# A change to a kernel

A Trainium2 kernel in Tile. Each change is traced through the code before it is run; then its result is given, and at the end why.

## The inputs

From the reference program:

~~~python
kernel_name = 'mk_seq_preln_d2_jaxref_r8_b7c2e4'
~~~

The reference program's inputs, by name, type and shape:

~~~text
L0_attn_x: float32 [8, 1024, 128]
L0_attn_Wq: float32 [256, 128]
L0_attn_Wkv_down: float32 [64, 128]
L0_attn_Wk_up: float32 [256, 64]
L0_attn_Wv_up: float32 [256, 64]
L0_attn_Wo: float32 [128, 256]
L0_ffn_gate_w: float32 [14, 128]
L0_ffn_w1: float32 [14, 128, 256]
L0_ffn_b1: float32 [14, 256]
L0_ffn_w2: float32 [14, 256, 128]
L0_ffn_b2: float32 [14, 128]
L1_attn_Wq: float32 [128, 128]
L1_attn_Wk: float32 [128, 128]
L1_attn_Wv: float32 [128, 128]
L1_attn_Wo: float32 [128, 128]
L1_ffn_router_w: float32 [8, 128]
L1_ffn_W1: float32 [8, 128, 512]
L1_ffn_b1: float32 [8, 512]
L1_ffn_W2: float32 [8, 512, 128]
L1_ffn_b2: float32 [8, 128]
~~~

## The kernel

This version passes the check below. Parts that the changes do not touch are left out, as marked.

~~~python
from contextlib import ExitStack
from types import SimpleNamespace
import concourse.bass as bass
import concourse.tile as tile
from concourse import mybir
from concourse._compat import with_exitstack
F32 = mybir.dt.float32
BF16 = mybir.dt.bfloat16
U32 = mybir.dt.uint32
AF = mybir.ActivationFunctionType
ALU = mybir.AluOpType
AX = mybir.AxisListType
PSUM = bass.MemoryType.PSUM
P = 128
NB = 8
T = 1024
D = 128
CPB = T // P
NCHUNK = NB * CPB
# ... lines 20 to 26 left out
TW0 = 256
TI0 = TW0 // P
NT0 = 2 * NB * T // TW0 + E0
REG0 = TW0 + CAP0
# ... lines 31 to 33 left out
H1, HD1 = 16, 8
VW = HD1 + 1
SUB = 64
LOW = 3e38
PAIR = 2
NPAIR = NCHUNK // PAIR
FEPS = 1e-6
E1, F1 = 8, 512
# ... lines 42 to 44 left out
NOT_AN_EXPERT = 1000.0
BLK = 512
CPK = BLK // P
NBLK = NB * T // BLK
NT1 = NB * T // TW0 + E1
ROWS1 = E1 * REG0 + TW0
RW1 = 2 * D + 1
L_W1, L_W2, L_B1, L_B2 = 0, F1, F1 + K1 * D, F1 + K1 * D + K1
L_END = L_B2 + D
C_ID, C_CAUS, C_LOW, C_BD, C_HM, C_I14, C_I8, C_SCAN = 0, 128, 264, 392, 536, 540, 554, 562
# ... lines 55 to 59 left out
C_END = C_TOK + NCHUNK
# ... lines 61 to 66 left out
):
    nc = tc.nc
    keep = ctx.enter_context(tc.tile_pool(name="keep", bufs=1))
    stat = ctx.enter_context(tc.tile_pool(name="stat", bufs=2))
# ... lines 71 to 75 left out
    cst = keep.tile([P, C_END], F32, name="cst")
    nc.scalar.dma_start(out=cst, in_=consts)
    ident = cst[:, C_ID:C_ID + P]
    causal = cst[:, C_CAUS:C_CAUS + SUB]
    below = cst[:, C_LOW:C_LOW + P]
# ... lines 81 to 84 left out
    ones = keep.tile([P, P], F32, name="ones")
# ... lines 86 to 88 left out
    xT = [None] * NB
    mvs = [keep.tile([P, CPB, 2], F32, name=f"mv{b}", tag=f"mv{b}") for b in range(NB)]
    rstds = [keep.tile([P, CPB], F32, name=f"rs{b}", tag=f"rs{b}") for b in range(NB)]
    def probabilities(b, w_sb, ne, psum, ptag):
        lg = psum.tile([P, CPB, ne], F32, name="lg", tag=ptag)
        for c in range(CPB):
            nc.tensor.matmul(
                lg[:, c, :], lhsT=xT[b][:, c * P:(c + 1) * P], rhs=w_sb, start=True, stop=True
            )
        shape = [P, CPB, ne]
        mx = stat.tile([P, CPB], F32, name="mx")
        nc.vector.tensor_reduce(mx, lg, AX.X, ALU.max)
        pr = stat.tile(shape, F32, name="pr", tag=f"pr{ne}")
        nc.vector.tensor_tensor(pr, lg, mx.unsqueeze(2).to_broadcast(shape), ALU.subtract)
        nc.scalar.activation(pr, pr, AF.Exp)
        sm = stat.tile([P, CPB], F32, name="sm")
        nc.vector.tensor_reduce(sm, pr, AX.X, ALU.add)
        nc.vector.reciprocal(sm, sm)
        nc.vector.tensor_tensor(pr, pr, sm.unsqueeze(2).to_broadcast(shape), ALU.mult)
        return pr
    def first_of_largest(pr, ne, indices, oh, fi):
        shape = [P, CPB, ne]
        pm = stat.tile([P, CPB], F32, name="pm")
        nc.vector.tensor_reduce(pm, pr, AX.X, ALU.max)
        cand = stat.tile(shape, F32, name="cand", tag=f"cand{ne}")
        nc.vector.tensor_tensor(cand, pr, pm.unsqueeze(2).to_broadcast(shape), ALU.is_equal)
        nc.vector.scalar_tensor_tensor(
            cand, cand, -NOT_AN_EXPERT, indices.unsqueeze(1).to_broadcast(shape), ALU.mult, ALU.add
        )
        nc.vector.tensor_reduce(fi, cand, AX.X, ALU.min)
        nc.vector.tensor_tensor(oh, cand, fi.unsqueeze(2).to_broadcast(shape), ALU.is_equal)
        return pm
# ... lines 121 to 129 left out
        tiles = tab.tile([P, ne], F32, name="tiles")
# ... lines 131 to 160 left out
        held = {}
# ... lines 162 to 173 left out
    dram = ctx.enter_context(tc.tile_pool(name="dram", bufs=1, space=bass.MemoryType.DRAM))
# ... lines 175 to 184 left out
    with ExitStack() as ph:
        wts = ph.enter_context(tc.tile_pool(name="a_w", bufs=1))
        work = ph.enter_context(tc.tile_pool(name="a_work", bufs=2))
        stat0 = ph.enter_context(tc.tile_pool(name="a_stat", bufs=2))
# ... lines 189 to 200 left out
        wq_sb = wts.tile([P, 2 * P], F32, name="wq_sb")
# ... lines 202 to 210 left out
        def load_rest():
# ... lines 212 to 214 left out
            nil = work.tile([P, TI0 * D], F32, name="nil", tag="nums", bufs=1)
# ... lines 216 to 229 left out
        def bank(shape=(P, BLK), name="big"):
            return big.tile(list(shape), F32, name=name, tag="big")
        class Norm:
            def __init__(self, b, c0, n, xn, xt):
                self.b, self.c0, self.n, self.xn, self.xt = b, c0, n, xn, xt
                self.off = stat0.tile([P, n], F32, name=f"off{n}", bufs=3)
                self.st = stat0.tile([P, n, 6], F32, name=f"bnst{n}", bufs=2)
# ... lines 237 to 241 left out
            def power(self):
                cs = slice(self.c0, self.c0 + self.n)
# ... lines 244 to 246 left out
            def offset(self):
                cs = slice(self.c0, self.c0 + self.n)
                nc.vector.scalar_tensor_tensor(
                    self.off, mvs[self.b][:, cs, 0], -1.0, rstds[self.b][:, cs], ALU.mult, ALU.mult
                )
# ... lines 252 to 314 left out
        def spread_rows():
# ... lines 316 to 324 left out
            for i in range(3):
                for h in range(4):
                    row = 32 * h + i
# ... lines 328 to 343 left out
        def weigh(n, qb, kc, e, den, half=None):
# ... lines 345 to 349 left out
            for h in range(4):
                c0 = (4 * g + h) * HD0
# ... lines 352 to 356 left out
        def settle(n, qb, pieces):
# ... lines 358 to 360 left out
            out_b, top = outs[b, 0], tops.pop(0)
# ... lines 362 to 376 left out
        moving = []
# ... lines 378 to 380 left out
        class Finish:
            def __init__(self, b, c0, n):
                self.b, self.c0, self.n = b, c0, n
                self.shape = [P, n, E0]
                self.flat = "p c e -> p (c e)"
            def project(self, i, n=CPK):
                b, c0 = self.b, self.c0 + i
# ... lines 388 to 397 left out
            def norm(self):
                b = self.b
                if (b, 1) not in outs:
                    outs[b, 1] = work.tile([P, CPB, D], F32, name="xn2", bufs=2)
                    xT[b] = work.tile([P, T], F32, name="xT")
                self.xn = outs[b, 1]
                return Norm(b, self.c0, self.n, self.xn, xT[b])
            def tile(self, name, shape=None, **kw):
                return stat0.tile([P, CPB, *(shape or self.shape)[2:]], F32, name=name, **kw)[:, :self.n]
            def logits(self):
                lg = bank(self.shape, "lg")
                for j in range(self.n):
                    c = self.c0 + j
                    nc.tensor.matmul(
                        lg[:, j, :], lhsT=xT[self.b][:, c * P:(c + 1) * P], rhs=gate_sb, start=True, stop=True
                    )
                mx = self.tile("mx", [P, self.n])
                nc.vector.tensor_reduce(mx, lg, AX.X, ALU.max)
                self.pr = self.tile("pr")
                nc.vector.tensor_tensor(
                    self.pr, lg, mx.unsqueeze(2).to_broadcast(self.shape), ALU.subtract
                )
            def exponentials(self):
                nc.scalar.activation(self.pr, self.pr, AF.Exp)
            def softmax(self):
                sm = self.tile("sm", [P, self.n])
                nc.vector.tensor_reduce(sm, self.pr, AX.X, ALU.add)
                nc.vector.reciprocal(sm, sm)
                nc.vector.tensor_tensor(
                    self.pr, self.pr, sm.unsqueeze(2).to_broadcast(self.shape), ALU.mult
                )
            def candidates(self, pr):
                pm = self.tile("pm", [P, self.n], bufs=4)
                nc.vector.tensor_reduce(pm, pr, AX.X, ALU.max)
                cand = self.tile("cand")
# ... lines 433 to 438 left out
            def choose(self, k, cand):
                fi = chosen[:, k, self.b, self.c0:self.c0 + self.n]
                nc.vector.tensor_reduce(fi, cand, AX.X, ALU.min)
                oh = self.tile(f"oh{k}_", bufs=2 - k)
                nc.vector.tensor_tensor(oh, cand, fi.unsqueeze(2).to_broadcast(self.shape), ALU.is_equal)
                return oh
            def first(self):
                self.p1, self.cand = self.candidates(self.pr)
# ... lines 447 to 462 left out
            def count(self):
                n = self.n
                both, ahead = (
                    stat0.tile([P, E0, CPB + 1], F32, name=name, bufs=1) for name in ("both", "ahead")
                )
                if n < CPB:
                    nc.vector.memset(both, 0.0)
                nc.vector.tensor_copy(both[:, :, 0], counts)
                nc.vector.tensor_tensor(
                    both[:, :, 1:n + 1].rearrange("p e c -> p c e"), self.oh1, self.oh2, ALU.add
                )
                flat = "p e c -> p (e c)"
                nc.vector.tensor_tensor_scan(
                    ahead.rearrange(flat), restart.rearrange(flat), both.rearrange(flat), 0.0, ALU.mult, ALU.add
                )
                nc.vector.tensor_copy(counts, ahead[:, :, CPB])
                self.both, self.ahead = both[:, :, 1:n + 1], ahead[:, :, :n]
            def rank(self):
                ps = bank([P, E0, self.n], "rk")
                nc.tensor.matmul(
                    ps.rearrange("p e c -> p (e c)"), lhsT=below, rhs=self.both, start=True, stop=False
                )
                nc.tensor.matmul(
                    ps.rearrange("p e c -> p (e c)"), lhsT=ones, rhs=self.ahead, start=False, stop=True
                )
                self.picks = []
                for oh in (self.oh1, self.oh2):
                    pick = self.tile("cand")
                    nc.vector.tensor_tensor(pick, ps.rearrange("p e c -> p c e"), oh, ALU.mult)
                    self.picks.append(pick)
            def places(self):
                n, b, c0 = self.n, self.b, self.c0
                at = stat0.tile([P, 2, CPB], U32, name="at")
                for k in range(2):
                    mine = ranks[:, k, b, c0:c0 + n]
                    nc.vector.tensor_reduce(mine, self.picks[k], AX.X, ALU.add)
                    to = self.tile("to", [P, n])
                    nc.vector.scalar_tensor_tensor(
                        to, chosen[:, k, b, c0:c0 + n], float(REG0), mine, ALU.mult, ALU.add
                    )
                    nc.vector.tensor_scalar(at[:, k, :n], to, float(TW0), None, ALU.add)
                xn = self.xn
                def move(j, k):
                    ins = nc.gpsimd.indirect_dma_start(
                        out=rows_in, out_offset=bass.IndirectOffsetOnAxis(ap=at[:, k, j:j + 1], axis=0),
                        in_=xn[:, c0 + j, :], in_offset=None,
                    )
                    tc.declare_no_dep(ins.ins, group="rows_in", reason="rows are distinct")
                    tc.add_to_no_dep_group("rows_in", ins.ins)
                    tc.keep_in_program_order(ins)
                moving.extend(lambda j=j, k=k: move(j, k) for j in range(n) for k in range(2))
# ... lines 514 to 528 left out
        xT[0] = work.tile([P, T], F32, name="xT")
# ... lines 530 to 557 left out
        def at(h, f, *args):
# ... lines 559 to 568 left out
        def start_norm(b, norms):
            xn = work.tile([P, CPB, D], F32, name="xn", bufs=1)
            xT[b] = work.tile([P, T], F32, name="xT")
            norms.append(Norm(b, 0, CPB, xn, xT[b]))
        def prepare(b):
            h0, norm = 64 * (b - 1), []
            at(h0, start_norm, b, norm)
            normalised(h0, norm, (0, 2, 4, 6), 6, 10, (11, 12, 13, 14), (13, 16))
            for i, h in enumerate((17, 20)):
                at(h0 + h, latent, b, i)
            for (of_k, i), h in zip(((True, 0), (False, 0), (True, 1), (False, 1)), (24, 25, 28, 29)):
                at(h0 + h, project, 2 * b, of_k, i)
            for i, h in enumerate((32, 33, 36, 37)):
                at(h0 + h, values, b, i)
            h1 = h0 + (64 if b < NB - 1 else 48)
            for (of_k, i), h in zip(((True, 0), (False, 0), (True, 1), (False, 1)), (0, 1, 4, 5)):
                at(h1 + h, project, 2 * b + 1, of_k, i)
# ... lines 586 to 611 left out
        for n, qb in blocks:
            for kc in range(CPB):
                for hp in range(2):
# ... lines 615 to 637 left out
                    if kc % 2 == 1 and hp == 1:
                        for i in range(4):
                            if not quiet:
                                pinned(nc.gpsimd.tensor_tensor, first[:, i, :], first[:, i, :], e[:, i, :], ALU.add)
                            else:
                                nc.vector.tensor_tensor(first[:, i, :], first[:, i, :], e[:, i, :], ALU.add)
                    if hp == 1:
                        weighing = (n, qb, kc, e)
                        if kc % 2 == 0:
                            first = e
                        else:
                            summing = (n, qb, kc, first)
                    if moving and (quiet or h % 4 == 2):
                        moving.pop(0)()
# ... lines 652 to 655 left out
                    for piece in todo.pop(h):
# ... lines 657 to 661 left out
        f = Finish(NB - 1, CPK, CPK)
        norm = f.norm()
        s = work.tile([P, BLK], F32, name="dens", bufs=1)
        num, den = (vds.pop((n, qb, d)) for d in (False, True))
        for i in range(CPK + 1):
            if i < CPK:
                cols = slice(i * P, (i + 1) * P)
                nc.vector.reciprocal(s[:, cols], den[:, cols])
                nc.vector.tensor_tensor(
                    outs[NB - 1, 0][:, n % 2, qb * BLK + i * P:qb * BLK + (i + 1) * P], num[:, cols], s[:, cols],
                    ALU.mult,
                )
            if i:
                f.project(i - 1, 1)
                norm.stats(i - 1, 1)
        norm.power()
        norm.offset()
        for i in range(0, CPK, 2):
            norm.scaled(i, shared=True)
        norm.turned(0)
        for piece in f.choice():
# ... lines 683 to 688 stand in the diff
        px = ph.enter_context(tc.tile_pool(name="b_px", bufs=2, space=PSUM, reuse_waits="tile"))
        ph_ps = ph.enter_context(tc.tile_pool(name="b_ph", bufs=4, space=PSUM, reuse_waits="tile"))
        py_ps = ph.enter_context(tc.tile_pool(name="b_py", bufs=2, space=PSUM, reuse_waits="tile"))
        tables0 = expert_tables(tab, px, "px", counts, E0, NT0)
        row_of = looked_up(tables0.row_j, NT0, mybir.EngineType.SP, E0 * REG0)
        expert_of = looked_up(tables0.exp_j, NT0, mybir.EngineType.DVE, E0 - 1)
        def fetch(j):
            r = row_of(j)
            t = work.tile([P, TI0, D], F32, name="xr", bufs=6)
            nc.sync.dma_start(
                out=t, in_=rows_in[bass.ds(r, TW0), :].rearrange("(p i) d -> p i d", i=TI0)
            )
            return t
        def stage(j):
            e = expert_of(j)
            t = work.tile([P, 1, B_END], F32, name="wt", bufs=3)
            nc.vector.tensor_copy(t, blob[:, bass.ds(e, 1), :])
            return t[:, 0, :]
        def turn(t):
            ps = px.tile([P, TI0, P], F32, name="px")
            for i in range(TI0):
                nc.tensor.transpose(ps[:, i, :], t[:, i, :], ident)
            xt = work.tile([P, TW0], F32, name="xt", bufs=3)
            nc.vector.tensor_copy(xt, ps.rearrange("p i t -> p (i t)"))
            return xt
        def hidden0(w, xt):
            g = work.tile([P, K0, TW0], F32, name="g", bufs=3)
            for k in range(K0):
                ps = ph_ps.tile([P, TW0], F32, name="ph")
# ... lines 718 to 722 left out
        def output0(j, t, w, g):
            ps = py_ps.tile([P, TI0, D], F32, name="py")
            for i in range(TI0):
# ... lines 726 to 730 left out
            y = work.tile([P, TI0, D], F32, name="y", bufs=4)
            nc.vector.tensor_tensor(
                y, ps, w[:, B_B2:B_B2 + D].unsqueeze(1).to_broadcast([P, TI0, D]), ALU.add
            )
            nc.vector.tensor_tensor(y, y, t, ALU.add)
            nc.gpsimd.dma_start(
                out=rows_out[j * TW0:(j + 1) * TW0, :].rearrange("(p i) d -> p i d", i=TI0), in_=y
            )
        with tc.manual_schedule(
            engines={mybir.EngineType.PE, mybir.EngineType.DVE, mybir.EngineType.SP}
        ):
            made, ahead = [], [fetch(j) for j in range(4)]
            t = ahead.pop(0)
            ready = [(t, stage(0), turn(t))]
            for j in range(NT0):
                if j + 4 < NT0:
                    ahead.append(fetch(j + 4))
                if ahead:
                    t = ahead.pop(0)
                    ready.append((t, stage(j + 1), turn(t)))
                t, w, xt = ready.pop(0)
# ... lines 752 to 757 stand in the diff
            for k in range(2):
                pick = work.tile(shape, F32, name="pick")
                nc.vector.tensor_tensor(
                    pick, chosen[:, k, b, :].unsqueeze(2).to_broadcast(shape),
                    cst[:, C_J:C_J + E0].unsqueeze(1).to_broadcast(shape), ALU.is_equal,
                )
                nc.vector.tensor_tensor(pick, pick, tables0.base.unsqueeze(1).to_broadcast(shape), ALU.mult)
                to = work.tile([P, CPB], F32, name="to")
                nc.vector.tensor_reduce(to, pick, AX.X, ALU.add)
# ... lines 767 to 781 stand in the diff
        pk = ph.enter_context(tc.tile_pool(name="c_pk", bufs=1, space=PSUM))
        pm = ph.enter_context(tc.tile_pool(name="c_pm", bufs=3, space=PSUM))
# ... lines 784 to 824 stand in the diff
        states, oTs, os_, atts, rows, xT2s = ({} for _ in range(6))
        def at_pair(p):
            b, i = divmod(p, PPB)
            return b, slice(PAIR * i, PAIR * i + PAIR)
        def tokens_of(p):
            b, cs = at_pair(p)
            return rows[b][:, cs, D:2 * D]
        def stats(p):
            x1 = tokens_of(p)
            st = stat1.tile([P, PAIR, 6], F32, name="bnst1")
            mv = stat1.tile([P, PAIR, 2], F32, name="mv1", bufs=6)
            for i in range(PAIR):
                nc.vector.bn_stats(st[:, i, :], x1[:, i, :])
                nc.vector.bn_aggr(mv[:, i, :], st[:, i, :])
            ve = stat1.tile([P, PAIR], F32, name="ve1")
            nc.vector.tensor_scalar(ve, mv[:, :, 1], LN_EPS, None, ALU.add)
            rs = stat1.tile([P, PAIR], F32, name="rs1", bufs=6)
            tc.keep_in_program_order(nc.gpsimd.tensor_tensor(rs, ve, mhalf[:, :PAIR], ALU.pow))
            norms[p] = mv, rs
        def offset(p):
            mv, rs = norms[p]
            off = stat1.tile([P, PAIR], F32, name="off", bufs=4)
            nc.vector.scalar_tensor_tensor(off, mv[:, :, 0], -1.0, rs, ALU.mult, ALU.mult)
            norms[p] = off, rs
        def normalise(dst, p):
            off, rs = norms.pop(p)
# ... lines 851 to 853 left out
                    dst[:, i, :], x1[:, i, :], AF.Identity, bias=off[:, i:i + 1], scale=rs[:, i:i + 1]
                )
        def gather(p):
            b, cs = at_pair(p)
            gots[p] = got = work.tile([P, PAIR, 2, D], F32, name="got", bufs=3)
            for i in range(PAIR):
                for k in range(2):
                    tc.keep_in_program_order(nc.gpsimd.indirect_dma_start(
                        out=got[:, i, k, :], out_offset=None, in_=rows_out,
                        in_offset=bass.IndirectOffsetOnAxis(
                            ap=found[:, b, k, cs.start + i:cs.start + i + 1], axis=0
                        ),
                    ))
# ... lines 867 to 873 stand in the diff
            accs[p] = work.tile([P, PAIR, D], F32, name="acc")
            for i in range(PAIR):
                c = cs.start + i
                nc.scalar.mul(accs[p][:, i, :], gots[p][:, i, 0, :], shares[:, 0, b, c:c + 1])
        def combine(p, i):
            b, cs = at_pair(p)
            acc, c = accs[p], cs.start + i
            nc.vector.scalar_tensor_tensor(
                acc[:, i, :], gots[p][:, i, 1, :], shares[:, 1, b, c:c + 1], acc[:, i, :], ALU.mult, ALU.add
            )
            if i == PAIR - 1:
                nc.vector.tensor_scalar(acc, acc, -100.0, 100.0, ALU.max, ALU.min)
                nc.vector.tensor_tensor(tokens_of(p), xs[b][:, cs, :], acc, ALU.add)
                stats(p)
        def transposed(dst, src):
            tp = pm.tile([P, PAIR, P], F32, name="tp", tag="pm")
            for i in range(PAIR):
                nc.tensor.transpose(tp[:, i, :], src[:, i, :], ident)
            nc.scalar.copy(dst, tp.rearrange("p c t -> p (c t)"))
        def front_norm(p):
            xns[p] = xn = work.tile([P, PAIR, D], F32, name="xn")
            normalise(xn, p)
        def front_transposed(p):
            xTs[p] = xt = work.tile([P, TP], F32, name="xTp", bufs=3)
            transposed(xt, xns.pop(p))
# ... lines 899 to 905 stand in the diff
            for j in range(4):
                nc.scalar.mul(qm[:, j, :], qk[:, 0, :], headmask[:, j:j + 1])
        def keys_values(p):
            ps = pm.tile([P, 2, PAIR, D], F32, name="kv_ps", tag="pm")
            xt = xTs.pop(p)
            for i in range(PAIR):
                cols = slice(i * P, (i + 1) * P)
                nc.tensor.matmul(ps[:, 0, i, :], lhsT=xt[:, cols], rhs=wkv_sb[:, D:], start=True, stop=True)
            for i in range(PAIR):
                cols = slice(i * P, (i + 1) * P)
                nc.tensor.transpose(ps[:, 1, i, :], qks[p][:, 1, cols], ident)
            kks[p] = kk = work.tile([P, PAIR, D], F32, name="kk", bufs=3)
            for s in range(2):
                r = slice(SUB * s, SUB * s + SUB)
                nc.scalar.copy(
                    vas[p % 4][r, :, s, :HD1], ps[r, 0].rearrange("p c (h m) -> p (c h) m", h=H1)
                )
            nc.scalar.copy(kk, ps[:, 1])
        def halves():
            return [(slice(SUB * s, SUB * s + SUB), s) for s in range(2)]
        sums = [None]
        def advance(p, i, s):
            if p % PPB == 0 and i == 0 and s == 0:
                states[p, 0, 0] = no_state
                sums[0] = pk.tile([P, H1 * VW], F32, name="sums")
            if p % PPB == PPB - 1 and i == PAIR - 1 and s == 1:
                return
            r = slice(SUB * s, SUB * s + SUB)
            nc.tensor.matmul(
                sums[0].rearrange("p (h m) -> p h m", h=H1), lhsT=kks[p][r, i, :], rhs=vas[p % 4][r, H1 * i:H1 * i + H1, s, :VW],
                start=p % PPB == 0 and i == 0 and s == 0, stop=True, skip_group_check=True,
            )
            state = work.tile([P, H1 * VW], F32, name="state", bufs=10)
            nc.vector.tensor_tensor(state, sums[0], blockdiag, ALU.mult)
            n = 2 * i + s + 1
            states[p + n // 4, n % 4 // 2, n % 2] = state
        def scores1(p):
            ams[p] = am = work.tile([P, 4, PAIR, 4, SUB], F32, name="am")
            shape = [P, PAIR * 4, SUB]
            flat = "p c h t -> p (c h) t"
            ps = [pa.tile([P, PAIR, 4, SUB], F32, name="a") for g in range(4)]
# ... lines 947 to 999 left out
        def divide(p):
            o = os_.pop(p)
            z = work.tile([P, PAIR * H1], F32, name="z")
            nc.vector.tensor_scalar(z, o.rearrange("p c r g s m -> p (c r g s) m")[:, :, HD1], FEPS, None, ALU.add)
            nc.vector.reciprocal(z, z)
            atts[p] = att = work.tile([P, PAIR, 2, 8, HD1], F32, name="att")
            for i in range(PAIR):
                nc.vector.tensor_tensor(
                    att[:, i].rearrange("p s r m -> p r s m"),
                    o[:, i].rearrange("p r g s m -> p (r g) s m")[:, :, :, :HD1],
                    z[:, H1 * i:H1 * i + H1].rearrange("p (r s) -> p r s", s=2).unsqueeze(3).to_broadcast(
                        [P, 8, 2, HD1]
                    ),
                    ALU.mult,
                )
        def att_transposed(p):
            att = atts[p]
            tp = pm.tile([P, PAIR, P], F32, name="tp", tag="pm")
            for i in range(PAIR):
                nc.tensor.transpose(tp[:, i, :], att[:, i].rearrange("p s r m -> p (s r m)"), ident)
            atts[p] = work.tile([P, PAIR, 2, SUB], F32, name="attT")
            nc.scalar.copy(atts[p], tp.rearrange("p c (l t) -> p c l t", l=2))
        def project_out(p):
            attT = atts.pop(p)
            py = pm.tile([P, PAIR, D], F32, name="py", tag="pm")
            for i in range(PAIR):
                for lo in range(2):
                    for r, s in halves():
                        nc.tensor.matmul(
                            py[r, i, :], lhsT=attT[r, i, lo, :], rhs=wo_sb[r, lo, :],
                            start=lo == 0, stop=lo == 1,
                        )
            nc.vector.tensor_tensor(tokens_of(p), py, tokens_of(p), ALU.add)
            stats(p)
        def back_norm(p):
            b, cs = at_pair(p)
            if p % PPB == 0:
                xT2s[b] = work.tile([P, T], F32, name="xT2", bufs=1)
            normalise(rows[b][:, cs, :D], p)
        def back_transposed(p):
# ... lines 1040 to 1076 stand in the diff
                in_=row[:, c, :], in_offset=None,
            )
# ... lines 1079 to 1088 stand in the diff
        def scatter(n):
# ... lines 1090 to 1128 stand in the diff
    with ExitStack() as ph:
        tab = ph.enter_context(tc.tile_pool(name="d_tab", bufs=1))
        over = tab.tile([1, 1], mybir.dt.int32, name="over")
        with ExitStack() as main:
            work = main.enter_context(tc.tile_pool(name="d_work", bufs=2))
            px = main.enter_context(tc.tile_pool(name="d_px", bufs=2, space=PSUM))
            ph_ps = main.enter_context(tc.tile_pool(name="d_ph", bufs=4, space=PSUM))
            py_ps = main.enter_context(tc.tile_pool(name="d_py", bufs=2, space=PSUM))
            tables = expert_tables(tab, px, "px", counts1, E1, NT1)
            most = tab.tile([1, 1], F32, name="most")
            nc.vector.tensor_reduce(most, tables.tot[0:1, 1:], AX.X, ALU.max)
            nc.vector.tensor_copy(over, most)
            row_of1 = looked_up(tables.row_j, NT1, mybir.EngineType.SP, E1 * REG0)
            expert_of1 = looked_up(tables.exp_j, NT1, mybir.EngineType.DVE, E1 - 1)
            def fetch1(j):
                r = row_of1(j)
                t = work.tile([P, TI0, RW1], F32, name="xr", bufs=6)
                nc.sync.dma_start(
                    out=t.rearrange("p i d -> p (i d)"),
                    in_=rows1[bass.ds(r, TW0), :].rearrange("(p i) d -> p (i d)", i=TI0),
                )
                return t
            def stage1(j):
                e = expert_of1(j)
                t = work.tile([P, 1, L_END], F32, name="wt", bufs=3)
                nc.vector.tensor_copy(t, blob_1[:, bass.ds(e, 1), :])
                return t[:, 0, :]
            def turn1(t):
                ps = px.tile([P, TI0, P], F32, name="px")
                for i in range(TI0):
                    nc.tensor.transpose(ps[:, i, :], t[:, i, :D], ident)
                xt = work.tile([P, TW0], F32, name="xt", bufs=3)
                nc.vector.tensor_copy(xt, ps.rearrange("p i t -> p (i t)"))
                return xt
            def hidden1(w, xt):
                g = work.tile([P, K1, TW0], F32, name="g", bufs=3)
                for k in range(K1):
                    ps = ph_ps.tile([P, TW0], F32, name="ph")
# ... lines 1167 to 1171 left out
            def output1(t, w, g):
                ps = py_ps.tile([P, TI0, D], F32, name="py")
# ... lines 1174 to 1179 left out
                at = work.tile([P, TI0], U32, name="to", bufs=4)
# ... lines 1181 to 1195 left out
            ):
                made, ahead = [], [fetch1(j) for j in range(4)]
# ... lines 1198 to 1214 left out
        with tc.If(crowd > CAP1):
            dropped(tc, nc, SimpleNamespace(
                pv=pv, ones=ones, below=below, scanmask=scanmask, ident=ident, blob_1=blob_1,
# ... lines 1218 to 1220 left out
def dropped(ph, tc, nc, v):
    res = ph.enter_context(tc.tile_pool(name="e_res", bufs=1))
    work = ph.enter_context(tc.tile_pool(name="e_work", bufs=2))
    psum = ph.enter_context(tc.tile_pool(name="e_ps", bufs=2, space=PSUM))
    ones, pv = v.ones, v.pv
# ... lines 1226 to 1231 left out
    def count(t):
        n = work.tile([P, E1], F32, name="n")
        nc.vector.tensor_reduce(n, t, AX.X, ALU.add)
        ps = psum.tile([P, E1], F32, name="pc", tag="pc")
        nc.tensor.matmul(ps, lhsT=ones, rhs=n, start=True, stop=True)
        return ps
    for i in range(STEPS1):
        bit = 0.5 ** i
        cand = work.tile([P, E1], F32, name="candidate")
# ... lines 1241 to 1245 left out
    above = res.tile(full, F32, name="above")
# ... lines 1247 to 1249 left out
    at = res.tile(full, F32, name="at")
    nc.vector.tensor_tensor(at, pv, wide(thr), ALU.is_equal)
    flat = "p e c -> p (e c)"
    before = psum.tile(full, F32, name="pc", tag="pc")
    nc.tensor.matmul(before.rearrange(flat), lhsT=v.below, rhs=at.rearrange(flat), start=True, stop=True)
    total = psum.tile(full, F32, name="pc", tag="pc")
    nc.tensor.matmul(total.rearrange(flat), lhsT=ones, rhs=at.rearrange(flat), start=True, stop=True)
    nc.vector.tensor_copy(cmp, v.scanmask.unsqueeze(1).to_broadcast(full))
    rank = res.tile(full, F32, name="rank")
# ... lines 1259 to 1270 left out
    to = res.tile([P, NCHUNK], F32, name="to_d")
    nc.vector.scalar_tensor_tensor(to, kept, float(NB * T), v.tok, ALU.mult, ALU.add)
    rows = res.tile([P, NCHUNK], U32, name="rows_d")
    nc.vector.tensor_copy(rows, to)
    w = v.blob_1[:, 0, :]
    for blk in range(NBLK):
        row = work.tile([P, CPK, RW1], F32, name="row")
# ... lines 1278 to 1290 left out
            ps = psum.tile([P, BLK], F32, name="ph")
            nc.tensor.matmul(ps, lhsT=w[:, L_W1 + k * P:L_W1 + (k + 1) * P], rhs=xt, start=True, stop=True)
            nc.scalar.activation(g[:, k, :], ps, AF.Relu, bias=w[:, L_B1 + k:L_B1 + k + 1])
        py = psum.tile([P, CPK, D], F32, name="py")
# ... lines 1295 to 1331 left out
def kernel(**inputs):
# ... lines 1333 to 1336 left out
    given = {
# ... lines 1338 to 1361 left out
        "wo1": np.tile(
# ... lines 1363 to 1378 left out
    for name, v in given.items():
        v = np.ascontiguousarray(v)
        arrays[f"in_{name}"] = v
        args.append(nc.dram_tensor(f"in_{name}", v.shape, mybir.dt.from_np(v.dtype), kind="ExternalInput").ap())
    args.append(nc.dram_tensor("out_x", (NB, T, D), F32, kind="ExternalOutput").ap())
# ... lines 1384 to 1387 left out
~~~

## The check

Each version is built for the chip and then run in the instruction-level simulator with its race detector on. The run must end, and the outputs must be finite and agree with the reference within bounds. A version can fail by a data race, a semaphore race, a deadlock, NaN or inf, wrong values, a read of memory that it has not written, or a refusal by the build. The simulator fills memory that was never written with NaN and refuses most reads of bytes that still belong to an earlier tile. Tile gives a tile its slot at its first write; tiles of one tag take their slots in the order in which the code first writes them, while other ready work may be reordered; a deadlock over slots is found when the kernel is built. The race detector takes semaphore waits and drains, with what follows from them, as order. Queue order serves between TensorE's matmuls and transposes, except in the row-tile case below; on another engine it does not order a compute instruction's write after an earlier compute instruction's read, whatever the distance. It also counts as data races, when nothing orders them, two engines on one PSUM bank and 32-partition quadrant, reads included; two matmuls from different row tiles of one tiling mode into one bank and quadrant; and two Pool instructions in which different Q7 cores both read or both write the same 16 partitions, the cores being counted from each operand's start partition. A wait on an engine's compute instruction covers its earlier compute instructions. Most reads of SBUF or PSUM bytes last written under another tensor's name are refused, padding included.

## Change 1, to the kernel above

~~~diff
--- before.py
+++ after.py
@@ -683,6 +683,47 @@
             piece()
         for piece in moving:
             piece()
+    wts1 = ctx.enter_context(tc.tile_pool(name="c_w", bufs=1, side="right"))
+    wq1_sb = wts1.tile([P, D], F32, name="wq1_sb")
+    wkv_sb = wts1.tile([P, 2 * D], F32, name="wkv1_sb")
+    wo_sb = wts1.tile([P, 2, D], F32, name="wo1_sb")
+    router_sb = wts1.tile([P, E1], F32, name="router_sb")
+    low = wts1.tile([SUB, 2, SUB], BF16, name="low")
+    later = wts1.tile([SUB, SUB], BF16, name="later")
+    no_state = wts1.tile([P, H1 * VW], F32, name="no_state")
+    restart1 = wts1.tile([P, E1, CPB + 1], F32, name="restart1")
+    vas = [wts1.tile([P, PAIR * H1, 2, 16], F32, name=f"va{i}") for i in range(4)]
+    nil1 = wts1.tile([P, TI0, RW1], F32, name="nil1")
+    counts1 = keep.tile([P, E1], F32, name="counts1")
+    rows1 = dram.tile([ROWS1, RW1], F32, name="rows1")
+    def load_layer1():
+        nc.sync.dma_start(out=wq1_sb, in_=wq1)
+        nc.sync.dma_start(out=wkv_sb, in_=wkv1)
+        nc.sync.dma_start(out=wo_sb, in_=wo1)
+        nc.sync.dma_start(out=router_sb, in_=router)
+    def make_layer1():
+        for s in range(2):
+            nc.vector.tensor_scalar(low[:, s, :], ident[:SUB, :SUB], -LOW, None, ALU.mult)
+        nc.vector.tensor_scalar(later, causal[:SUB, :], -1.0, 1.0, ALU.mult, ALU.add)
+        nc.gpsimd.memset(nil1, 0.0)
+        nc.gpsimd.memset(nil1[:, :, 2 * D:], float(NB * T))
+        nc.gpsimd.memset(counts1, 0.0)
+        nc.gpsimd.memset(no_state, 0.0)
+        nc.gpsimd.memset(restart1, 1.0)
+        nc.gpsimd.memset(restart1[:, :, 0], 0.0)
+        for va in vas:
+            nc.gpsimd.memset(va, 0.0)
+            for i in range(2):
+                nc.gpsimd.memset(va[SUB * i:SUB * i + SUB, :, i, HD1], 1.0)
+    def store_nil():
+        flat = nil1.rearrange("p i d -> p (i d)")
+        nc.sync.dma_start(
+            out=rows1[:E1 * REG0, :].rearrange("(e r) d -> e r d", e=E1)[:, :TW0, :].rearrange(
+                "e (p i) d -> p e (i d)", i=TI0
+            ),
+            in_=flat.unsqueeze(1).to_broadcast([P, E1, TI0 * RW1]),
+        )
+        nc.sync.dma_start(out=rows1[E1 * REG0:, :].rearrange("(p i) d -> p (i d)", i=TI0), in_=flat)
     with ExitStack() as ph:
         tab = ph.enter_context(tc.tile_pool(name="b_tab", bufs=1, reuse_waits="tile"))
         work = ph.enter_context(tc.tile_pool(name="b_work", bufs=2, reuse_waits="tile"))
@@ -752,6 +793,11 @@
                 made.append((j, t, w, hidden0(w, xt)))
                 if len(made) > 1:
                     output0(*made.pop(0))
+                if j == 8:
+                    load_layer1()
+                    make_layer1()
+                if j == 40:
+                    store_nil()
             output0(*made.pop(0))
         shape = [P, CPB, E0]
         for b in range(NB):
@@ -767,15 +813,10 @@
                 nc.vector.tensor_tensor(found[:, b, k, :], ranks[:, k, b, :], to, ALU.subtract)
     layer0w.close()
     pv = keep.tile([P, E1, NCHUNK], F32, name="pv")
-    counts1 = keep.tile([P, E1], F32, name="counts1")
-    nc.gpsimd.memset(counts1, 0.0)
-    rows1 = dram.tile([ROWS1, RW1], F32, name="rows1")
     late = ctx.enter_context(tc.tile_pool(name="late", bufs=1))
     blob_1 = late.tile([P, E1, L_END], F32, name="blob_1")
     where1 = late.tile([P, NCHUNK], U32, name="where1")
-    nc.sync.dma_start(out=blob_1, in_=blob1)
     with ExitStack() as ph:
-        wts = ph.enter_context(tc.tile_pool(name="c_w", bufs=1))
         work = ph.enter_context(tc.tile_pool(name="c_work", bufs=2))
         pa = ph.enter_context(tc.tile_pool(name="c_pa", bufs=4, space=PSUM))
         stat1 = ph.enter_context(tc.tile_pool(name="c_stat", bufs=2))
@@ -784,41 +825,6 @@
         ph.enter_context(tc.manual_schedule(
             engines={mybir.EngineType.PE, mybir.EngineType.DVE, mybir.EngineType.Activation}
         ))
-        wq_sb = wts.tile([P, D], F32, name="wq1_sb")
-        nc.scalar.dma_start(out=wq_sb, in_=wq1)
-        wkv_sb = wts.tile([P, 2 * D], F32, name="wkv1_sb")
-        nc.scalar.dma_start(out=wkv_sb, in_=wkv1)
-        wo_sb = wts.tile([P, 2, D], F32, name="wo1_sb")
-        nc.scalar.dma_start(out=wo_sb, in_=wo1)
-        router_sb = wts.tile([P, E1], F32, name="router_sb")
-        nc.scalar.dma_start(out=router_sb, in_=router)
-        low = wts.tile([SUB, 2, SUB], BF16, name="low")
-        later = wts.tile([SUB, SUB], BF16, name="later")
-        no_state = wts.tile([P, H1 * VW], F32, name="no_state")
-        vas = []
-        for i in range(4):
-            va = wts.tile([P, PAIR * H1, 2, 16], F32, name=f"va{i}")
-            vas.append(va)
-        def prepare():
-            for s in range(2):
-                nc.vector.tensor_scalar(low[:, s, :], ident[:SUB, :SUB], -LOW, None, ALU.mult)
-            nc.vector.tensor_scalar(later, causal[:SUB, :], -1.0, 1.0, ALU.mult, ALU.add)
-            nc.gpsimd.memset(no_state, 0.0)
-            for va in vas:
-                nc.gpsimd.memset(va, 0.0)
-                for i in range(2):
-                    nc.gpsimd.memset(va[SUB * i:SUB * i + SUB, :, i, HD1], 1.0)
-            nil = work.tile([P, TI0, RW1], F32, name="nil", bufs=1)
-            nc.gpsimd.memset(nil, 0.0)
-            nc.gpsimd.memset(nil[:, :, 2 * D:], float(NB * T))
-            flat = nil.rearrange("p i d -> p (i d)")
-            nc.sync.dma_start(
-                out=rows1[:E1 * REG0, :].rearrange("(e r) d -> e r d", e=E1)[:, :TW0, :].rearrange(
-                    "e (p i) d -> p e (i d)", i=TI0
-                ),
-                in_=flat.unsqueeze(1).to_broadcast([P, E1, TI0 * RW1]),
-            )
-            nc.sync.dma_start(out=rows1[E1 * REG0:, :].rearrange("(p i) d -> p (i d)", i=TI0), in_=flat)
         PPB = CPB // PAIR
         TP = PAIR * P
         gots, accs, norms, xns, xTs, qks, qms, kks, ams = ({} for _ in range(9))
@@ -867,7 +873,7 @@
         def weigh1(p):
             b, cs = at_pair(p)
             if p % PPB == 0:
-                rows[b] = work.tile([P, CPB, RW1], F32, name="row", bufs=4)
+                rows[b] = work.tile([P, CPB, RW1], F32, name="row", bufs=5)
                 nc.vector.tensor_copy(
                     rows[b][:, :, 2 * D], cst[:, C_TOK + b * CPB:C_TOK + (b + 1) * CPB]
                 )
@@ -899,7 +905,7 @@
         def front_project(p):
             qks[p] = qk = work.tile([P, 2, TP], F32, name="qk", bufs=4)
             ps = pm.tile([P, 2, TP], F32, name="qk_ps", tag="pm")
-            for i, w in enumerate((wq_sb, wkv_sb[:, :D])):
+            for i, w in enumerate((wq1_sb, wkv_sb[:, :D])):
                 nc.tensor.matmul(ps[:, i, :], lhsT=w, rhs=xTs[p], start=True, stop=True)
             nc.vector.tensor_scalar(qk, ps, 0.0, FEPS, ALU.max, ALU.add)
             qms[p] = qm = work.tile([P, 4, TP], F32, name="qm")
@@ -1040,37 +1046,86 @@
             b, cs = at_pair(p)
             transposed(xT2s[b][:, cs.start * P:cs.stop * P], rows[b][:, cs, :D])
         moving = []
-        def route(b):
-            row = rows.pop(b)
-            xT[b] = xT2s.pop(b)
-            pr = probabilities(b, router_sb, E1, pm, "pm")
-            shape = [P, CPB, E1]
-            flat = "p c e -> p (c e)"
-            oh = stat.tile(shape, F32, name="ohb")
-            which = stat.tile([P, CPB], F32, name="which")
-            top = first_of_largest(pr, E1, cst[:, C_I8:C_I8 + E1], oh, which)
-            nc.vector.tensor_tensor(
-                pv[:, :, b * CPB:(b + 1) * CPB].rearrange("p e c -> p c e"), oh,
-                top.unsqueeze(2).to_broadcast(shape), ALU.mult,
-            )
-            ahead = stat.tile(shape, F32, name="ahead1")
-            nc.vector.tensor_copy(ahead[:, 0, :], counts1)
-            for c in range(CPB - 1):
-                nc.vector.tensor_tensor(ahead[:, c + 1, :], ahead[:, c, :], oh[:, c, :], ALU.add)
-            nc.vector.tensor_tensor(counts1, ahead[:, CPB - 1, :], oh[:, CPB - 1, :], ALU.add)
-            def ranks1():
-                ps = pm.tile(shape, F32, name="rk", tag="pm")
-                nc.tensor.matmul(ps.rearrange(flat), lhsT=below, rhs=oh.rearrange(flat), start=True, stop=False)
-                nc.tensor.matmul(ps.rearrange(flat), lhsT=ones, rhs=ahead.rearrange(flat), start=False, stop=True)
-                pick = stat.tile(shape, F32, name="cand", tag=f"cand{E1}")
-                nc.vector.tensor_tensor(pick, ps, oh, ALU.mult)
-                to = stat.tile([P, CPB], F32, name="to1")
-                nc.vector.tensor_reduce(to, pick, AX.X, ALU.add)
-                nc.vector.scalar_tensor_tensor(to, which, float(REG0), to, ALU.mult, ALU.add)
-                at = where1[:, b * CPB:(b + 1) * CPB]
-                nc.vector.tensor_scalar(at, to, float(TW0), None, ALU.add)
-                moving.extend(lambda c=c: move(row, at, c) for c in range(CPB))
-            return ranks1
+        class Route:
+            def __init__(self, b, c0, n):
+                self.b, self.c0, self.n = b, c0, n
+                self.shape = [P, n, E1]
+            def tile(self, name, shape=None):
+                return stat1.tile([P, CPB, *(shape or self.shape)[2:]], F32, name=name, bufs=1)[:, :self.n]
+            def logits(self):
+                lg = pm.tile(self.shape, F32, name="lg", tag="pm")
+                for j in range(self.n):
+                    c = self.c0 + j
+                    nc.tensor.matmul(
+                        lg[:, j, :], lhsT=xT2s[self.b][:, c * P:(c + 1) * P], rhs=router_sb, start=True, stop=True
+                    )
+                mx = self.tile("mx1", [P, self.n])
+                nc.vector.tensor_reduce(mx, lg, AX.X, ALU.max)
+                self.pr = self.tile("pr1")
+                nc.vector.tensor_tensor(
+                    self.pr, lg, mx.unsqueeze(2).to_broadcast(self.shape), ALU.subtract
+                )
+            def exponentials(self):
+                nc.scalar.activation(self.pr, self.pr, AF.Exp)
+            def softmax(self):
+                sm = self.tile("sm1", [P, self.n])
+                nc.vector.tensor_reduce(sm, self.pr, AX.X, ALU.add)
+                nc.vector.reciprocal(sm, sm)
+                nc.vector.tensor_tensor(
+                    self.pr, self.pr, sm.unsqueeze(2).to_broadcast(self.shape), ALU.mult
+                )
+            def first(self):
+                self.top = self.tile("top", [P, self.n])
+                nc.vector.tensor_reduce(self.top, self.pr, AX.X, ALU.max)
+                self.cand = self.tile("cand1")
+                nc.vector.tensor_tensor(
+                    self.cand, self.pr, self.top.unsqueeze(2).to_broadcast(self.shape), ALU.is_equal
+                )
+                nc.vector.scalar_tensor_tensor(
+                    self.cand, self.cand, -NOT_AN_EXPERT,
+                    cst[:, C_I8:C_I8 + E1].unsqueeze(1).to_broadcast(self.shape), ALU.mult, ALU.add,
+                )
+            def choose(self):
+                self.which = self.tile("which", [P, self.n])
+                nc.vector.tensor_reduce(self.which, self.cand, AX.X, ALU.min)
+                self.oh = self.tile("oh")
+                nc.vector.tensor_tensor(
+                    self.oh, self.cand, self.which.unsqueeze(2).to_broadcast(self.shape), ALU.is_equal
+                )
+            def count(self):
+                n = self.n
+                mine, ahead = (stat1.tile([P, E1, CPB + 1], F32, name=name, bufs=1) for name in ("mine", "ahead1"))
+                if n < CPB:
+                    nc.vector.memset(mine, 0.0)
+                nc.vector.tensor_copy(mine[:, :, 0], counts1)
+                nc.vector.tensor_copy(mine[:, :, 1:n + 1].rearrange("p e c -> p c e"), self.oh)
+                flat = "p e c -> p (e c)"
+                nc.vector.tensor_tensor_scan(
+                    ahead.rearrange(flat), restart1.rearrange(flat), mine.rearrange(flat), 0.0, ALU.mult, ALU.add
+                )
+                nc.vector.tensor_copy(counts1, ahead[:, :, CPB])
+                self.mine, self.ahead = mine[:, :, 1:n + 1], ahead[:, :, :n]
+            def rank(self):
+                ps = pm.tile([P, E1, self.n], F32, name="rk", tag="pm")
+                flat = "p e c -> p (e c)"
+                nc.tensor.matmul(ps.rearrange(flat), lhsT=below, rhs=self.mine, start=True, stop=False)
+                nc.tensor.matmul(ps.rearrange(flat), lhsT=ones, rhs=self.ahead, start=False, stop=True)
+                self.pick = self.tile("cand1")
+                nc.vector.tensor_tensor(self.pick, ps.rearrange("p e c -> p c e"), self.oh, ALU.mult)
+            def places(self):
+                b, c0, n = self.b, self.c0, self.n
+                to = self.tile("to1", [P, n])
+                nc.vector.tensor_reduce(to, self.pick, AX.X, ALU.add)
+                nc.vector.scalar_tensor_tensor(to, self.which, float(REG0), to, ALU.mult, ALU.add)
+                cs = slice(b * CPB + c0, b * CPB + c0 + n)
+                nc.vector.tensor_scalar(where1[:, cs], to, float(TW0), None, ALU.add)
+                moving.extend(lambda c=c: move(rows[b], where1[:, b * CPB:(b + 1) * CPB], c) for c in range(c0, c0 + n))
+            def keep_top(self):
+                c0 = self.b * CPB + self.c0
+                nc.vector.tensor_tensor(
+                    pv[:, :, c0:c0 + self.n].rearrange("p e c -> p c e"), self.oh,
+                    self.top.unsqueeze(2).to_broadcast(self.shape), ALU.mult,
+                )
         def move(row, at, c):
             ins = nc.gpsimd.indirect_dma_start(
                 out=rows1, out_offset=bass.IndirectOffsetOnAxis(ap=at[:, c:c + 1], axis=0),
@@ -1079,10 +1134,11 @@
             tc.declare_no_dep(ins.ins, group="rows1", reason="rows are distinct")
             tc.add_to_no_dep_group("rows1", ins.ins)
             tc.keep_in_program_order(ins)
-        for p in range(3):
-            gather(p)
-        prepare()
-        ranking = None
+        gathered = [0]
+        def gather_to(n):
+            for p in range(gathered[0], min(n, NPAIR)):
+                gather(p)
+            gathered[0] = max(n, gathered[0])
         def stage(p, f, *args):
             if 0 <= p < NPAIR:
                 f(p, *args)
@@ -1090,39 +1146,70 @@
             for _ in range(n):
                 if moving:
                     moving.pop(0)()
-        for t in range(-4, NPAIR + 6):
-            stage(t + 4, weigh1)
+        def combined(p):
+            weigh1(p)
+            combine(p, 0)
+            combine(p, 1)
+        routes1 = {PPB * b + PPB + 2: Route(b, 0, CPB) for b in range(NB - 1)}
+        routes1[NPAIR] = Route(NB - 1, 0, CPB // 2)
+        routes1[NPAIR + 2] = Route(NB - 1, CPB // 2, CPB // 2)
+        slots = {}
+        for at, r in routes1.items():
+            apart = at < NPAIR
+            for n, slot, pieces in (
+                (0, 2, (r.logits,)), (1, 0, (r.exponentials,)), (1, 1, (r.softmax, r.first)),
+                (2, 0, (r.choose,)), (2, 1, (r.count,)), (3, 0, (r.rank,)), (3, 1, (r.places, r.keep_top)),
+            ):
+                if not apart:
+                    n, slot = (1, 1) if at == NPAIR and n else (0, 2)
+                slots.setdefault((at + n, slot), []).extend(pieces)
+        def pieces(t, slot):
+            for f in slots.pop((t, slot), ()):
+                f()
+        gather_to(2)
+        combined(0)
+        offset(0)
+        front_norm(0)
+        front_transposed(0)
+        combined(1)
+        gather_to(3)
+        front_project(0)
+        combined(2)
+        gather_to(4)
+        offset(1)
+        front_norm(1)
+        front_transposed(1)
+        offset(2)
+        for t in range(NPAIR + 3):
+            stage(t + 3, weigh1)
             stage(t + 2, front_norm)
-            stage(t + 4, combine, 0)
-            stage(t - 3, offset)
-            stage(t - 3, back_norm)
+            stage(t + 3, combine, 0)
             stage(t, scores1)
             stage(t - 1, advance, 1, 1)
+            stage(t - 3, offset)
             stage(t, keys_values)
-            stage(t + 4, combine, 1)
-            if t + 7 >= 3:
-                stage(t + 7, gather)
-            scatter(1)
+            stage(t + 2, front_transposed)
+            stage(t + 3, combine, 1)
+            gather_to(t + 7 if t > 2 else 5 + 2 * t if t < 2 else 8)
             stage(t - 1, within)
-            stage(t + 2, front_transposed)
+            stage(t - 2, att_transposed)
+            stage(t - 3, back_norm)
             stage(t, advance, 0, 0)
-            stage(t - 2, att_transposed)
-            stage(t - 3, back_transposed)
+            pieces(t, 0)
             stage(t + 1, front_project)
             stage(t, advance, 0, 1)
+            stage(t + 3, offset)
+            pieces(t, 1)
             stage(t - 1, turned)
             stage(t - 1, divide)
+            stage(t - 3, back_transposed)
+            stage(t - 2, project_out)
             stage(t, advance, 1, 0)
-            stage(t - 2, project_out)
-            stage(t + 3, offset)
-            scatter(2)
-            if ranking:
-                ranking()
-                ranking = None
-            if t - 3 >= 0 and (t - 3) % PPB == PPB - 1:
-                ranking = route((t - 3) // PPB)
-        if ranking:
-            ranking()
+            pieces(t, 2)
+            if 4 <= t < 4 + E1:
+                nc.scalar.dma_start(out=blob_1[:, t - 4, :], in_=blob1[:, t - 4, :])
+            scatter(3)
+        assert not slots
         for piece in moving:
             piece()
     out_rows = out.rearrange("b t d -> (b t) d")
~~~

### Trace

**Step 1. Hunks in order.**
- Hunk 1: opens pool `c_w` on `side="right"` from `ctx`, before phase B. It holds `wq1_sb`, `wkv1_sb`, `wo1_sb`, `router_sb`, `low`, `later`, `no_state`, `restart1`, four `va`, and `nil1`. `counts1` and `rows1` are created earlier. It adds `load_layer1`, `make_layer1`, `store_nil`.
- Hunk 2: calls them at j == 8 and j == 40.
- Hunk 3: drops the old `counts1`, `rows1` and the single `blob_1` load.
- Hunk 4: drops the old weights and `prepare`.
- Hunk 5: `row` goes from bufs 4 to 5.
- Hunk 6: renames `wq_sb` to `wq1_sb`.
- Hunk 7: class `Route` replaces `route`, with `stat1` tags at bufs=1.
- Hunks 8 and 9: a new prologue, `gather_to`, the `slots` table, a reordered loop, and `blob_1` loaded in eight pieces.

**Step 2. Do the phase B insertions run, and who writes each new tile?** `NT0 = 2*8*1024/256 + 14 = 78`, taking 14 experts from the width of the `C_I14` field, so j reaches 8 and 40. The four weights come by `nc.sync.dma_start`. `low` and `later` are DVE writes from `ident` and `causal`, which were loaded long before. `no_state`, `restart1`, `nil1`, `counts1` and `va` are Pool memsets of whole tiles, followed by sub-slices. `restart1[:, :, 0] = 0` follows the 1.0 fill. Every tile is filled under its own name, so no unwritten byte is left for a reader.

**Step 3. Can SP block at j == 40?** `store_nil` on SP waits on the `nil1` memsets, which were traced at j == 8. Pool's other work there is the `rows_out` stores, each waiting on a DVE `y`. The rows fetched at j ≤ 40 precede the store on SP, and the memsets wait on none of the later fetches. No cycle forms. The `rows1` stores precede every `move` in program text, and the no-dep group holds only the moves, so the store-to-move dependence remains.

**Step 4. Pool memsets over different Q7 cores.** `va[64:128, ...]` starts at partition 64 after a full memset of `va`, so different cores write the same partitions. The Trainium skill (GPSIMD, dispatch) says queue order does not order the cores and a semaphore wait is needed. The bytes overlap within one tile, so this is a tracked write-after-write, and no `declare_no_dep` covers it. The wait is therefore generated.

**Step 5. Pool nesting and space.** `wts1` must outlive `layer0w.close()`. The side that `layer0w` uses is among the lines left out. If it is left, the right-hand pool does not disturb its stack. Sizes per partition: weights 512+1024+1024+32, `low` 256, `later` 128, `no_state` 576, `restart1` 288, `va` 4·2048 = 8192, `nil1` 2056. That is about 14 KB, now live in B and D too. Phase C gains 8·257·4 = 8224 bytes for the fifth `row`. The totals cannot be formed from the printed lines.

**Step 6. Gathers against `got` bufs=3.** Prologue: gathers 0,1; combine 0; combine 1; gather 2; combine 2; gather 3. The slot of 3 is that of 0, already combined. At t=0, combine 3, then gather 4. At t=1, combine 4, then gathers 5,6, needing 2,3. At t=2, combine 5, then gather 7. At t=3, combine 6, then gathers 8,9, needing 5,6. At t=10, combine 13, then gather 16, needing 13. At t=28, combine 31; the gathers are capped by `min(n, NPAIR)`. Each freed slot's last reader is issued before its reuse.

**Step 7. Norm state.** `front_norm(t+2)` needs `offset(t+2)`: the prologue gives 0, 1 and 2, and step t−1 gives `stage(t + 3, offset)` after. Back side: `project_out(p)` at t=p+2 sets `norms[p]`, `offset(p)` at p+3 precedes `back_norm(p)`. The front entry was popped at p−2. `mv1` and `rs1` at 6 and `off` at 4 hold more than the two or three live entries.

**Step 8. Other rotating tiles.** `xTp` (3): `keys_values(t)` reads before `front_transposed(t+2)` writes, leaving t+1 and t+2. `front_project(0)` runs in the prologue, `front_project(1)` at t=0. `qk` and `qm` are still allocated after `within(t-1)` and before `turned(t-1)`, as before. `att_transposed(t-2)` precedes `divide(t-1)` and `project_out(t-2)`. Printed `pm` tiles are written and read within one function. The bodies of `within` and `turned` are left out, but their order relative to the advances is kept.

**Step 9. The router over the single `xT2`.** Route b sits at t = 4b+6. Its `logits` is in slot 2, after `back_transposed(4b+3)` of that same step. The next batch's first `xT2` write comes at t = 4b+7, after the PE reads were issued. The last batch: t=32 slot 2 follows `back_transposed(29)` and reads chunks 0 to 3; t=34 slot 2 follows `back_transposed(31)`.

**Step 10. Do bufs=1 `Route` tiles overlap across routes?** The tight place is b=6 at 30: choose (32,0), count (32,1), rank (33,0), places and keep_top (33,1). The route at 32 writes `mx1` and `pr1` at (32,2), after b=6's last `pr` read at (31,1). Its remaining pieces are appended to (33,1), behind b=6's `places, keep_top`, since `routes1` inserts b=6 first. `top`, `oh`, `which`, `cand1`, `mine` are all consumed by then. `assert not slots` holds because 34 is the last t.

**Step 11. Values.** `mine` column 0 is `counts1`, columns 1..n the one-hots, zeros behind when n=4. The scan restarts at column 0 of each expert, so `ahead[:, :, :n]` is counts before each chunk and column 8 the new total. `below` over `mine` plus `ones` over `ahead` is the old rank in expert-major layout. Both matmuls form one group, start then stop. Scan inputs are all SBUF at partition 0.

**Step 12. `row` lifetime and `blob_1`.** Places for b at 4b+9; `scatter(3)` drains eight moves by 4b+11. `rows[b+5]` is first written at 4b+17, so no slot cycle. The lambda captures local `b`, and `rows` is no longer popped. `blob_1` pieces 0 to 7 load at t=4..11, all before phase D. `for at, r` shadows phase A's `at`, whose uses are over; `move` has its own parameter.

**Step 13. Weighing.** No fault was found. The riskiest new access is the b=7 half route taking `cand1`, `top` and `mine` at (33,1) beside b=6; the ordered `slots.setdefault(...).extend(pieces)` closes it. What remains is unseen: the side of `layer0w` and the SBUF totals, which would show as a build refusal. The forecast is a pass.

Verdict before the run: it passes the check (chance of passing: 80 in 100).

### Result

The version passed the check. It also gave the right result on a Trainium2 chip.

## Why change 1 passed

A near version deadlocked:

~~~text
DeadlockException: Deadlock detected!
Tile top_22753 (needed by I-22754, InstTensorReduce from kernel.py::1079) is waiting for a slot of tag 'top' (without tag= or offset=, a tile's tag is its name) of pool 'c_stat' (bufs=1); all of that tag's slots are held by top_22571.
If the tiles on a line above must be live at the same time, raise bufs= for their tag or give some of them another tag.
  line 1469, in kernel: with tile.TileContext(nc) as tc:
~~~

From that version to this one:

~~~diff
--- before.py
+++ after.py
@@ -1162,5 +1162,5 @@
             ):
                 if not apart:
-                    n, slot = (at == NPAIR and n > 0), 0 if at == NPAIR and n > 0 else 2
+                    n, slot = (1, 1) if at == NPAIR and n else (0, 2)
                 slots.setdefault((at + n, slot), []).extend(pieces)
         def pieces(t, slot):
@@ -1207,4 +1207,6 @@
             stage(t, advance, 1, 0)
             pieces(t, 2)
+            if 4 <= t < 4 + E1:
+                nc.scalar.dma_start(out=blob_1[:, t - 4, :], in_=blob1[:, t - 4, :])
             scatter(3)
         assert not slots
~~~

The weakest place is the hand-over from the b=6 route to the first half of b=7, because every `Route.tile` tag has bufs=1. Route b=6 sits at 30: `r.rank` at (33, 0), then `r.places, r.keep_top` at (33, 1). `keep_top` is the last reader of its `top`. In this version `n, slot = (1, 1) if at == NPAIR and n else (0, 2)` puts b=7's pieces after `logits` at (33, 1). `routes1` lists b=6 earlier, so `extend(pieces)` places them behind `keep_top`, and `top` is free when `first` writes it.

The near version's line parses as n = (at == NPAIR and n > 0) with slot 0, so those pieces land at (33, 0), behind b=6's `rank` but before its `keep_top`. There `first` writes a new `top`, a TensorReduce, while the old one still has a reader later in the code. The message names this: `top_22753` waits for tag 'top' of 'c_stat' (bufs=1), held by `top_22571`. It does not name the routes; that they are b=6 and b=7 follows from the code. The rule, that tiles of one tag take slots in code order, comes from the check; that `top_22571` still held the slot comes from the message, and its later reader could not go first because `manual_schedule` fixes DVE's order. The near version also lacked any load of `blob_1`; that fault was not reached, and its effect is not run.

The trace in hindsight. Step 10 decided it: it found the tight place at (33, 1) and the insertion order that keeps b=6 in front, which the near version's deadlock confirms. Step 5 is false in its space count: "four `va` ... 4·2048 = 8192" and "about 14 KB". Each `va` is 32·2·16 = 1024 F32 values, 4096 bytes, so four take 16384 and the pool's tiles add up to 22280 bytes before padding. Step 12's "Places for b at 4b+9" holds for b = 0 to 6 only; b=7 has its places at 33 and 34. Steps 5 and 8 rested partly on left-out lines: the side of `layer0w`, the SBUF totals, and the bodies of `within` and `turned`. The pass settles the space and pool-nesting doubts.

To carry over. When work is split into pieces run from a slot table and their tiles have bufs=1, list for each tag the last reader of one user and the first write of the next, including their order inside a shared slot.
